# A change to a kernel

A Trainium2 kernel in raw Bass. Each change is traced through the code before it is run; then its result is given, and at the end why.

## The inputs

From the reference program:

~~~python
kernel_name = 'mk_xattn_seq_d2_seqx_r8_058e45'
~~~

The reference program's inputs, by name, type and shape:

~~~text
x: float32 [8, 256, 128]
ctx_1024: float32 [8, 512, 128]
mask_BxS2_bf1: bool [8, 512]
L0_xattn_swq: float32 [128, 128]
L0_xattn_sbq: float32 [128]
L0_xattn_swk: float32 [128, 128]
L0_xattn_sbk: float32 [128]
L0_xattn_swv: float32 [128, 128]
L0_xattn_sbv: float32 [128]
L0_xattn_swo: float32 [128, 128]
L0_xattn_sbo: float32 [128]
L0_xattn_cwq: float32 [128, 128]
L0_xattn_cbq: float32 [128]
L0_xattn_cwk: float32 [128, 128]
L0_xattn_cbk: float32 [128]
L0_xattn_cwv: float32 [128, 128]
L0_xattn_cbv: float32 [128]
L0_xattn_cwo: float32 [128, 128]
L0_xattn_cbo: float32 [128]
L0_xattn_w1: float32 [128, 512]
L0_xattn_b1: float32 [512]
L0_xattn_w2: float32 [512, 128]
L0_xattn_b2: float32 [128]
L0_xattn_g1: float32 [128]
L0_xattn_be1: float32 [128]
L0_xattn_g2: float32 [128]
L0_xattn_be2: float32 [128]
L0_xattn_g3: float32 [128]
L0_xattn_be3: float32 [128]
L1_xattn_Wq: float32 [128, 128]
L1_xattn_Wk: float32 [128, 128]
L1_xattn_Wv: float32 [128, 128]
L1_xattn_Wo: float32 [128, 128]
L1_xattn_g_q: float32 [128]
L1_xattn_g_c: float32 [128]
L1_xattn_g_out: float32 [128]
~~~

## The kernel

This version passes the check below. Parts that the changes do not touch are left out, as marked.

~~~python
from contextlib import ExitStack
import numpy as np
import concourse.bass as bass
from concourse import mybir
ALU = mybir.AluOpType
ACT = mybir.ActivationFunctionType
AX = mybir.AxisListType
F32 = mybir.dt.float32
BF16 = mybir.dt.bfloat16
U8 = mybir.dt.uint8
U32 = mybir.dt.uint32
B, LQ, LK, D, H, FF, WIN = 8, 256, 512, 128, 16, 512, 64
DH = D // H
P = 128
QT = LQ // P
CT_N = LK // P
BLK = WIN
NBLK = LQ // BLK
PAD = BLK
SCALE = float(DH) ** -0.5
NEG = -1.0e30
CAP = 1.0e20
TINY = 1.0e-30
LN_EPS, RMS_EPS = 1e-5, 1e-6
QUADS = H // 4
PAIRS = (3, 2, 1)
NG = sum(PAIRS)
HALF = P // 2
LOCAL = H // 2
ROW_X = DH * NG
ROW_0 = ROW_X + 3
ROW_M = HALF - 3
STACKS = 3
KEYS = (LQ, LK, LK)
TILES = (QUADS, H, H)
MAXT = (QT * QUADS, QT * H, QT * H)
UNITS = 3 * B
class Unit:
    def __init__(self, index):
        self.index = index
        self.stage, self.batch = divmod(index, B)
        self.parity, self.stack = index % 2, index % STACKS
def unit(index):
    return Unit(index) if 0 <= index < UNITS else None
ACT_SMALL = ("XC", "Q", "K", "V", "A", "T", "H")
DVE_SMALL = ("B", "M0", "M1", "D", "O", "F")
FIRST_STEP = "XC Q K"
SECOND_STEP = "XC Q K X X V M0 X X B"
SELF = "S XC B3 S raw Q M1 K X D P0 X A S P1 X M0 O S X V P2"
LAST_SELF = ("X S XC X B3 X S raw Q X M1 D X P0 X K X S A X X P1 X S X M0 X O X X V X P2 X")
CROSS_FFN = ("X S XC X S B3 X S raw Q X S K M1 X H P0a X S D X P0b F X S X S A P1a X S sq0 O X S P1b X S V sq1 X S "
             "M0 P2a X S T sq2 X S P2b X S S P3a S")
CROSS = ("X S XC X S B3 X S raw Q X S K M1 X S P0a X S D X S P0b X S A P1a X S O X S P1b X S V sq0 X S M0 P2a "
         "X S sq1 X S P2b X S T sq2 X S P3a")
LAST_STEP = "B3 raw D A O"
ALL = (0, 1, 2, 3)
SQUARES_OF = {"sq0": (0, 1), "sq1": (2, 3), "sq2": (4, 5)}
class Step:
    def __init__(self, i):
        self.i = i
        self.main, self.nxt, self.n, self.ahead = unit(i), unit(i + 1), unit(i + 2), unit(i + 3)
        self.far = unit(i + 4)
        self.before, self.old = unit(i - 1), unit(i - 2)
        self.ffn, self.ffn_old = (u if u is not None and u.stage == 1 else None for u in (unit(i - 2), unit(i - 3)))
        self.items = [item for item in self.all_items() if item[1] is not None]
    def order(self):
        if self.i < 0:
            return FIRST_STEP if self.i == -2 else SECOND_STEP
        if self.main is None:
            return LAST_STEP
        if self.main.stage == 0:
            return SELF if self.nxt.stage == 0 else LAST_SELF
        return CROSS_FFN if self.ffn_old is not None else CROSS
    def unit_of(self, name):
        if name in ("XC", "Q", "K"):
            return self.n
        if name in ("V", "M0"):
            return self.nxt
        if name == "M1":
            return self.main
        if name in ("D", "A", "O"):
            return self.before
        if name == "B":
            return unit(0)
        return self.ffn if name == "T" else self.ffn_old
    def all_items(self):
        tile = pair = 0
        for name in self.order().split():
# ... lines 89 to 104 left out
            else:
                yield "act" if name in ACT_SMALL else "dve", self.unit_of(name), name
STEPS = [Step(i) for i in range(-2, UNITS + 1)]
def ring_places():
    act, dve = {}, {}
    for s in STEPS:
        for kind, u, what in s.items:
            if kind == "scores":
                act["S", u.index, what] = len(act)
            elif kind == "maxima":
                dve["X", u.index, 2 * what] = len(dve)
                dve["X", u.index, 2 * what + 1] = len(dve)
            elif kind == "act":
                act[what, u.index] = len(act)
            elif kind == "dve":
                dve[what, u.index] = len(dve)
    return act, dve
ACT_AT, DVE_AT = ring_places()
ACT_RING, DVE_RING = 2, 3
def values_before(u, quad=0, chunk=0):
    done = sum(4 if i < B else 8 for i in range(u.index))
    return done + (quad if u.stage == 0 else 2 * quad + chunk // 2)
def values_after(u):
    return values_before(u) + (4 if u.stage == 0 else 8)
STACK_LOADS = 16 * 4
def mask_loads(u):
    return 32 * ((u.index - u.stack) // STACKS - (2 * B + (u.stack - 2 * B) % STACKS - u.stack) // STACKS + 1)
def two_layer_kernel(nc, a, out):
    with ExitStack() as ctx:
        def sb(name, shape, dt=F32):
            return ctx.enter_context(nc.sbuf_tensor(name, shape, dt))
        def sem(name):
            return ctx.enter_context(nc.semaphore(name))
        aps = ctx.enter_context(nc.psum_tensor("aps", [P, ACT_RING, 1024], F32))
        dps = ctx.enter_context(nc.psum_tensor("dps", [P, DVE_RING, 512], F32))
        pv = ctx.enter_context(nc.psum_tensor("pv", [P, 512], F32))
# ... lines 141 to 162 left out
        nsq, nsum, nms, nrs = sb("nsq", [P, D]), sb("nsum", [P, 6]), sb("nms", [P, 6]), sb("nrs", [P, 6])
        minushalf, spare = sb("minushalf", [P, 8]), sb("spare", [P, 8])
        x2, x2b = sb("x2", [P, QT, D]), [sb(f"x2b{i}", [P, QT, D]) for i in range(2)]
        x2T = sb("x2T", [P, LQ])
        hT = sb("hT", [P, FF // P, LQ])
        class Norm:
            def __init__(self, name):
                self.y, self.z, self.zg = (sb(name + end, [P, QT, D]) for end in ("_y", "_z", "_zg"))
                self.bst, self.bag = sb(name + "_bst", [P, QT, 6]), sb(name + "_bag", [P, QT, 2])
                self.sq, self.ysum = sb(name + "_sq", [P, D]), sb(name + "_ysum", [P, QT])
                self.ms, self.rs = sb(name + "_ms", [P, QT]), sb(name + "_rs", [P, QT])
                self.summed, self.stats = sem(name + "_summed"), sem(name + "_stats")
                self.root, self.normed, self.scaled = sem(name + "_root"), sem(name + "_normed"), sem(name + "_scaled")
        attn_norm, ffn_norm = Norm("attn"), Norm("ffn")
        ident = sb("ident", [P, P])
        identb = sb("identb", [P, P], BF16)
# ... lines 179 to 193 left out
        b2b = rows[:, 2, :]
        gam = [rows[:, 3 + i, :] for i in range(4)]
        bet = [rows[:, 7 + i, :] for i in range(3)]
        kmu = sb("kmu", [B, LK], U8)
        kmask = sb("kmask", [B, LK], BF16)
        qd = nc.dram_tensor("q_parts", [P, NG, LQ], BF16).ap()
        kd = nc.dram_tensor("k_parts", [P, NG, LK], BF16).ap()
        kmd = nc.dram_tensor("key_mask_rows", [B, LK], BF16).ap()
        qd_rows = qd.rearrange("(h d) g q -> (d g) h q", d=DH)
        kd_rows = kd.rearrange("(h d) g q -> (d g) h q", d=DH)
        x_first, win_loaded, first_loaded = sem("x_first"), sem("win_loaded"), sem("first_loaded")
        masks_loaded, ffn_loaded = sem("masks_loaded"), sem("ffn_loaded")
        consts_loaded, x_loaded = sem("consts_loaded"), sem("x_loaded")
        stack_zeroed = [sem(f"stack_zeroed{i}") for i in range(STACKS)]
        stack_rows = [sem(f"stack_rows{i}") for i in range(STACKS)]
        mask_rows = [sem(f"mask_rows{i}") for i in range(STACKS)]
        zeros_loaded = [sem(f"zeros_loaded{i}") for i in range(STACKS)]
        mask_loaded, mask_made, mask_stored = sem("mask_loaded"), sem("mask_made"), sem("mask_stored")
        zero_set, pads_set, values_set, power_set = sem("zero_set"), sem("pads_set"), sem("values_set"), sem("power_set")
        split_set = sem("split_set")
        qk_weights, v_weights, bias_cols, bias_made = (sem("qk_weights"), sem("v_weights"), sem("bias_cols"),
                                                       sem("bias_made"))
        ctx_loaded = [sem("ctx_loaded0"), sem("ctx_loaded1")]
        squares_summed, means_made, inputs_normed = sem("squares_summed"), sem("means_made"), sem("inputs_normed")
        act_filled, act_emptied = sem("act_filled"), sem("act_emptied")
        dve_filled, dve_emptied = sem("dve_filled"), sem("dve_emptied")
        q_steps, k_steps = sem("q_steps"), sem("k_steps")
        q_stored, k_stored = sem("q_stored"), sem("k_stored")
        stacks_loaded = sem("stacks_loaded")
        m_steps = [sem("m_steps0"), sem("m_steps1")]
        mrows_loaded = [sem("mrows_loaded0"), sem("mrows_loaded1")]
        pv_done, raw_copied = sem("pv_done"), sem("raw_copied")
        den_steps = sem("den_steps")
        xb_ready, x_ready, x2_steps = sem("xb_ready"), sem("x_ready"), sem("x2_steps")
        out_stored = sem("out_stored")
        waits_passed = sem("waits_passed")
        SQUARES = QT + CT_N
        def alone(eng):
            eng.sem_inc(waits_passed, 1)
        def rows_in(g, first, last):
            return slice(HALF * g + first, HALF * g + last)
        def halves(t):
            return t.rearrange("p t (g l) -> p t g l", g=2)
        def by_halves(weights):
            return weights.rearrange("p (a b e) -> p b a e", b=2, e=2 * DH)
        def as_halves(weights):
            return weights.rearrange("p (b a e) -> p b a e", b=2, a=QUADS)
        def ctx_loads(u):
            return 16 * ((u.index - B) // 2 + 1)
        def in_cross(u):
            return u.index - B
        def in_last(u):
            return u.index - 2 * B
        def load_rows(eng):
            for g in range(2):
                eng.dma_start(kst[0][rows_in(g, ROW_M, HALF), :, :], a["c_ones"][:, 0:LOCAL, :]
                              ).then_inc(stack_rows[0], 16)
                eng.dma_start(qst[0][rows_in(g, ROW_X, ROW_0), :, :], a["c_ones"][:, 0:LOCAL, 0:LQ]
                              ).then_inc(stack_rows[0], 16)
                slopes = a["c_slopes"].rearrange("r (a b c) k -> r a b c k", b=2, c=2)
                for c in range(2):
                    eng.dma_start(kst[0][rows_in(g, ROW_X, ROW_0), :, PAD:PAD + LQ].rearrange(
# ... lines 256 to 261 left out
        def copy_rows(eng, i):
            for g in range(2):
                eng.dma_start(kst[i][rows_in(g, ROW_X, HALF), :, :], kst[0][rows_in(g, ROW_X, HALF), :, :]
                              ).then_inc(stack_rows[i], 16)
                eng.dma_start(qst[i][rows_in(g, ROW_X, ROW_0), :, :], qst[0][rows_in(g, ROW_X, ROW_0), :, :]
                              ).then_inc(stack_rows[i], 16)
        block = ctx.enter_context(nc.Block())
        def const_loads():
            yield wo[:, :, :], a["w_out"]
            yield rows[:, :, :], a["vectors"].rearrange("(o v) d -> o v d", o=1).to_broadcast([P, 10, D])
            yield pick[:, :], a["c_pick"]
        FIRST = 16 * 3
        CONSTS = 16 * len(list(const_loads()))
        STACK_ROWS = (16 * 10, 16 * 4, 16 * 4)
        @block.sync
        def _(sp):
# ... lines 278 to 287 left out
            def load_context(u):
                if u.index >= B + 2:
                    if u.stage == 1 or u.index - 2 < 2 * B:
                        sp.wait_ge(act_filled, ACT_AT["XC", u.index - 2] + 1)
                    else:
                        sp.wait_ge(inputs_normed, in_last(u) - 1)
                sp.dma_start(cin[u.parity][:, :, :], a["ctx_1024"][u.batch].rearrange("(t p) d -> p t d", p=P)
                             ).then_inc(ctx_loaded[u.parity], 16)
            def store_q(n):
                if n.index > 0:
                    sp.wait_ge(stacks_loaded, STACK_LOADS * n.index)
                sp.wait_ge(q_steps, 3 * n.index + 3)
                at = 0
                for count in PAIRS:
                    sp.dma_start(qd[:, at:at + count, :], qs[:, 0:count, :]).then_inc(q_stored, 16)
                    at += count
            def store_k(n):
                nk = KEYS[n.stage]
                sp.wait_ge(k_steps, 3 * n.index + 3)
                at = 0
                for part, count in enumerate(PAIRS):
                    sp.dma_start(kd[:, at:at + count, 0:nk], ks[:, part:part + 1, 0:nk].to_broadcast([P, count, nk])
                                 ).then_inc(k_stored, 16)
                    at += count
            def load_mask(n):
                if n.index >= STACKS:
                    old = unit(n.index - STACKS)
                    sp.wait_ge(act_filled, ACT_AT["S", old.index, TILES[old.stage] - 1] + 1)
                for g in range(2):
                    extra = kst[n.stack][rows_in(g, ROW_X, ROW_0), :, :]
                    if n.stage == 1 and n.batch < STACKS:
                        sp.dma_start(extra, a["c_zeros"]).then_inc(zeros_loaded[n.stack], 16)
                    elif n.stage == 2:
                        src = kmd[n.batch].rearrange("(o p k) -> o p k", o=1, p=1)
                        sp.dma_start(extra[0:1, :, :], src.to_broadcast([1, LOCAL, LK])
                                     ).then_inc(mask_rows[n.stack], 16)
            def load_stacks(n):
                nk = KEYS[n.stage]
                col = PAD if n.stage == 0 else 0
                k, q = kst[n.stack], qst[n.stack]
                if n.index < STACKS:
                    sp.wait_ge(stack_rows[n.stack], STACK_ROWS[n.stack])
                sp.wait_ge(q_stored, 48 * n.index + 48)
                for g in range(2):
                    sp.dma_start(q[rows_in(g, 0, ROW_X), :, :], qd_rows[:, LOCAL * g:LOCAL * g + LOCAL, :]
                                 ).then_inc(stacks_loaded, 16)
                sp.wait_ge(k_stored, 48 * n.index + 48)
                for g in range(2):
                    sp.dma_start(k[rows_in(g, 0, ROW_X), :, col:col + nk],
                                 kd_rows[:, LOCAL * g:LOCAL * g + LOCAL, 0:nk]).then_inc(stacks_loaded, 16)
            def store_out(u):
                sp.wait_ge(attn_norm.scaled, u.index + 1)
                sp.dma_start(out[u.batch].rearrange("(t p) d -> p t d", p=P), attn_norm.zg[:, :, :]
                             ).then_inc(out_stored, 16)
            def load_maxima(u, half):
                mine = slice(LOCAL // 2 * half, LOCAL // 2 * half + LOCAL // 2)
                sp.wait_ge(dve_emptied, DVE_AT[f"M{half}", u.index] + 1)
                for g in range(2):
                    sp.dma_start(qst[u.stack][rows_in(g, ROW_M, HALF), mine, :], mT[half][12 * g:12 * g + 12, :]
                                 ).then_inc(mrows_loaded[half], 16)
            for s in STEPS:
# ... lines 349 to 354 left out
                if s.i == 0:
                    sp.dma_start(w1[:, :], a["L0_xattn_w1"]).then_inc(ffn_loaded, 16)
                    sp.dma_start(w2[:, :, :], a["L0_xattn_w2"].rearrange("(f p) d -> p f d", p=P)
                                 ).then_inc(ffn_loaded, 16)
                    sp.dma_start(kmu[:, :], a["mask_BxS2_bf1"]).then_inc(mask_loaded, 16)
                if s.i == 2:
                    sp.wait_ge(mask_made, 1)
                    sp.dma_start(kmd, kmask[:, :]).then_inc(mask_stored, 16)
                if s.main is not None:
                    load_maxima(s.main, 1)
                if s.far is not None and s.far.stage > 0:
                    load_context(s.far)
                if s.n is not None:
                    if s.n.index == 2 * B:
                        sp.wait_ge(mask_stored, 16)
                    load_mask(s.n)
                    store_q(s.n)
                    store_k(s.n)
                early = s.i == -2 or s.i >= B
                if s.n is not None and early:
                    load_stacks(s.n)
                if s.nxt is not None:
                    load_maxima(s.nxt, 0)
                if s.n is not None and not early:
                    load_stacks(s.n)
                if s.old is not None and s.old.stage == 2:
                    store_out(s.old)
            store_out(unit(UNITS - 1))
            sp.wait_ge(out_stored, 16 * B)
        @block.tensor
        def _(pe):
            pe.wait_ge(x_first, 32)
            def act_entry(*key):
                at = ACT_AT[key]
                if at >= ACT_RING:
                    pe.wait_ge(act_emptied, at - ACT_RING + 1)
                return aps[:, at % ACT_RING, :]
            def dve_entry(*key):
                at = DVE_AT[key]
                if at >= DVE_RING:
                    pe.wait_ge(dve_emptied, at - DVE_RING + 1)
                return dps[:, at % DVE_RING, :]
            def one_hot(g):
                return identb[rows_in(g, 0, HALF), HALF * g:HALF * g + BLK]
            def scores(u, t):
                if t % (TILES[u.stage] // 2) == 0:
                    pe.wait_ge(mrows_loaded[t // (TILES[u.stage] // 2)], 32 * u.index + 32)
                dst = act_entry("S", u.index, t)
                k, q = kst[u.stack], qst[u.stack]
                if u.stage == 0:
                    for g in range(2):
                        nc.tensor.matmul(dst[:, 512 * g:512 * g + 512].rearrange("p (c q) -> p c q", q=BLK),
                                         band[rows_in(g, 0, HALF), :],
                                         one_hot(g).rearrange("p (o q) -> p o q", o=1).to_broadcast([BLK, 8, BLK]),
                                         start=True, stop=False, skip_group_check=True)
                    for j in range(2):
                        for c in range(NBLK):
# ... lines 412 to 427 left out
            def max_scores(u, n):
                if n == 0:
# ... lines 430 to 434 left out
                    if u.index == 0:
                        pe.wait_ge(masks_loaded, 32)
                    if u.stage == 1 and u.batch < STACKS:
                        pe.wait_ge(zeros_loaded[u.stack], 32)
                tile, four = n // 2 % QT, n // 4
# ... lines 440 to 484 left out
            def act_small(name, u):
# ... lines 486 to 488 left out
                if name == "XC":
# ... lines 490 to 496 left out
                    for t in range(QT):
                        src = xn[:, t, :] if s == 2 else xs[:, u.batch, t, :]
                        mm = nc.tensor.transpose(dst[:, t * P:(t + 1) * P], src, ident[:, :])
                    if s > 0:
# ... lines 501 to 503 left out
                elif name == "Q":
                    pe.wait_ge(act_emptied, ACT_AT["XC", u.index] + 1)
                    if u.batch == 0:
                        pe.wait_ge(qk_weights, 2 * s + 1)
                    mm = nc.tensor.matmul(dst[:, 0:LQ], w[f"q{s}"], x[:, PAD:], start=True, stop=True)
                elif name == "K":
                    pe.wait_ge(act_emptied, ACT_AT["XC", u.index] + 1)
                    if u.batch == 0:
                        pe.wait_ge(qk_weights, 2 * s + 2)
                    mm = nc.tensor.matmul(dst[:, 0:KEYS[s]], w[f"k{s}"], x[:, PAD:] if s == 0 else ct,
                                          start=True, stop=True)
                elif name == "V":
                    if u.index == 0:
                        pe.wait_ge(win_loaded, 16)
                        pe.wait_ge(pads_set, 2)
                    if u.batch == 0 and s == 2:
                        pe.wait_ge(v_weights, 1)
                    pe.wait_ge(act_emptied, ACT_AT["XC", u.index] + 1)
# ... lines 522 to 532 left out
                elif name == "H":
                    pe.wait_ge(act_emptied, ACT_AT["T", u.index] + 1)
                    if u.batch == 0:
                        pe.wait_ge(ffn_loaded, 32)
                    for f in range(FF // P):
# ... lines 538 to 574 left out
            for s in STEPS:
                for kind, u, what in s.items:
# ... lines 577 to 580 left out
                    elif kind == "values":
                        weighted_values(u, *what)
                    elif kind == "act":
                        act_small(what, u)
                    elif kind == "dve":
                        dve_small(what, u)
        @block.scalar
        def _(act):
            act.dma_start(identb[:, :], a["c_identb"]).then_inc(masks_loaded, 16)
            act.dma_start(band[:, :], a["c_mask_q"][:, 1, :]).then_inc(masks_loaded, 16)
            act.wait_ge(power_set, 1)
            nc.scalar.copy(spare[:, :], minushalf[:, :])
            for dst, src in const_loads():
                act.dma_start(dst, src).then_inc(consts_loaded, 16)
            def entry(*key):
                act.wait_ge(act_filled, ACT_AT[key] + 1)
                return aps[:, ACT_AT[key] % ACT_RING, :]
            def exponentials(u, t):
                src = entry("S", u.index, t)
                quad, part = (t, 0) if u.stage == 0 else (t // 4, t % 4)
                if part % 2 == 0 and u.index > 0:
                    old = unit(u.index - 1)
                    act.wait_ge(pv_done, values_before(old, quad, 0 if old.stage == 0 else 2 if u.stage == 0 else part) + 1)
                nc.scalar.activation(probs[:, quad, part * 1024:(part + 1) * 1024], src, ACT.Exp, scale=SCALE
                                     ).then_inc(act_emptied, 1)
            def take(name, u):
                s = u.stage
                src = entry(name, u.index)
                if name == "XC":
                    n = LQ if s == 0 else LQ + LK
                    nc.scalar.copy(xc[u.parity][:, PAD:PAD + n], src[:, 0:n]).then_inc(act_emptied, 1)
                elif name in ("Q", "K"):
                    n = LQ if name == "Q" else KEYS[s]
                    dst, parts, steps, stored = (qf, qs, q_steps, q_stored) if name == "Q" else (kf, ks, k_steps, k_stored)
                    if u.index == 0:
                        act.wait_ge(first_loaded, FIRST)
                    if u.index > 0:
                        act.wait_ge(steps, 3 * u.index)
                        act.wait_ge(stored, 48 * u.index)
                    for to in (dst[:, 0:n], parts[:, 0, 0:n]):
                        if s == 2:
                            ins = nc.scalar.copy(to, src[:, 0:n])
                        else:
                            col = 2 * s + (name == "K")
                            ins = nc.scalar.activation(to, src[:, 0:n], ACT.Identity, bias=qk_cols[:, col:col + 1])
                    ins.then_inc(act_emptied, 1)
                elif name == "V":
                    if u.index < 2:
                        act.wait_ge(values_set, 2)
                    else:
                        act.wait_ge(pv_done, values_after(unit(u.index - 2)))
                    for gg in range(2):
                        first = 4 * gg
                        ins = nc.scalar.copy(
                            vp[u.parity][:, :, :, :].rearrange("p c (r h) e -> p (c r) h e", r=2)
                            [:, :, first:first + 4, 16 * gg:16 * gg + DH],
                            src[:, 0:512].rearrange("p (c r h d) -> p (c r) h d", c=4, r=2, d=DH)
                            [:, :, first:first + 4, :])
                    ins.then_inc(act_emptied, 1)
                elif name == "A":
                    if u.index > 0:
                        act.wait_ge(dve_filled, DVE_AT["O", u.index - 1] + 1)
                    nc.scalar.copy(attT[:, :], src[:, 0:LQ]).then_inc(act_emptied, 1)
                elif name == "T":
                    nc.scalar.copy(x2T[:, :], src[:, 0:LQ]).then_inc(act_emptied, 1)
                elif name == "H":
                    if u.batch > 0:
                        act.wait_ge(dve_filled, DVE_AT["F", u.index - 1] + 1)
                    for f in range(FF // P):
                        ins = nc.scalar.activation(hT[:, f, :], src[:, f * LQ:(f + 1) * LQ], ACT.Gelu,
                                                   bias=cols[:, 6 + f:7 + f])
                    ins.then_inc(act_emptied, 1)
            def copy_raw(u):
                act.wait_ge(pv_done, values_after(u))
                if u.index > 0:
                    act.wait_ge(dve_filled, DVE_AT["D", u.index - 1] + 1)
                nc.scalar.copy(raw[:, :], pv[:, :]).then_inc(raw_copied, 1)
            def square_inputs(u, which):
                if which[0] == 0:
                    act.wait_ge(x_ready, u.index - B + 1)
                    act.wait_ge(ctx_loaded[u.parity], ctx_loads(u))
                    if u.batch > 0:
                        act.wait_ge(means_made, 2 * in_last(u))
                for k in which:
                    src = xs[:, u.batch, k, :] if k < QT else cin[u.parity][:, k - QT, :]
                    if in_last(u) * SQUARES + k > 0:
                        act.wait_ge(squares_summed, in_last(u) * SQUARES + k)
                    nc.scalar.activation(nsq[:, :], src, ACT.Square, accum_out=nsum[:, k:k + 1]
                                         ).then_inc(squares_summed, 1)
            for s in STEPS:
                for kind, u, what in s.items:
                    if kind == "scores":
                        exponentials(u, what)
                    elif kind == "act":
                        take(what, u)
                    elif kind == "raw":
                        copy_raw(u)
                    elif kind == "squares":
                        square_inputs(u, what)
        @block.vector
        def _(dve):
            nc.vector.memset(minushalf[:, :], -0.5).then_inc(power_set, 1)
            nc.vector.memset(zero[:, :], 0.0).then_inc(zero_set, 1)
            nc.vector.memset(kst[2][:, :, :].bitcast(U32), 0).then_inc(stack_zeroed[2], 1)
            nc.vector.memset(qst[2][:, :, :].bitcast(U32), 0).then_inc(stack_zeroed[2], 1)
            dve.wait_ge(win_loaded, 16)
            for s in range(3):
                if s == 2:
                    dve.wait_ge(first_loaded, FIRST)
                for i, n in enumerate("qk"):
                    dst, src = as_halves(w[n + str(s)]), by_halves(win[:, 3 * s + i, :])
                    if s == 2:
                        ins = nc.vector.tensor_scalar(dst, src, cols[:, 4 + i:5 + i], None, ALU.mult)
                    else:
                        ins = nc.vector.tensor_copy(dst, src)
                    ins.then_inc(qk_weights, 1)
            nc.vector.tensor_scalar(w["v2"], win[:, 8, :], cols[:, 5:6], None, ALU.mult).then_inc(v_weights, 1)
            for i in range(2):
                nc.vector.memset(xc[i][:, 0:PAD], 0.0).then_inc(pads_set, 1)
            dve.wait_ge(zero_set, 1)
            for s in range(2):
                nc.vector.tensor_scalar(bvb[:, s, :], zero[:, :], cols[:, 10 + s:11 + s], None, ALU.add
                                        ).then_inc(bias_cols, 1)
            for i in range(2):
                nc.vector.memset(vp[i][:, :, :, :], 0.0).then_inc(zero_set, 1)
            for i in range(2):
                dve.wait_ge(zero_set, 2 + i)
                for gg in range(2):
                    for r in range(2):
                        heads = slice(4 * (2 * r + gg), 4 * (2 * r + gg) + 4)
                        ins = nc.vector.memset(vp[i][:, :, heads, 16 * gg + DH:16 * gg + 2 * DH], 1.0)
                ins.then_inc(values_set, 1)
            def make_key_mask():
                dve.wait_ge(mask_loaded, 16)
                nc.vector.tensor_scalar(kmask[:, :], kmu[:, :], -NEG, NEG, ALU.mult, ALU.add).then_inc(mask_made, 1)
            def entry(*key):
                dve.wait_ge(dve_filled, DVE_AT[key] + 1)
                return dps[:, DVE_AT[key] % DVE_RING, :]
            def maximum(u, n):
                src = entry("X", u.index, n)
                half = n // (MAXT[u.stage] // 2)
                if n % (MAXT[u.stage] // 2) == 0 and u.index > 0:
                    dve.wait_ge(m_steps[half], 5 * u.index)
                g, tile = n % 2, n // 2 % QT
                if u.stage == 0:
                    at = 8 * half + 4 * g
                    ins = nc.vector.tensor_reduce(negmax[:, tile, at:at + 4], src.rearrange("p (h k) -> p h k", h=4),
                                                  AX.X, ALU.max, negate=True)
                else:
                    at = 8 * half + 4 * g + n // 4 % 4
                    ins = nc.vector.tensor_reduce(negmax[:, tile, at:at + 1], src, AX.X, ALU.max, negate=True)
                ins.then_inc(dve_emptied, 1)
            def take(name, u):
                s = u.stage
                src = entry(name, u.index)
                if name == "B":
                    dve.wait_ge(consts_loaded, CONSTS)
                    nc.vector.tensor_tensor(bo2[0][:, :], src[:, 0:D], bob[0], ALU.add).then_inc(bias_made, 1)
                    nc.vector.tensor_tensor(bo2[1][:, :], src[:, D:2 * D], bob[1], ALU.add).then_inc(dve_emptied, 1)
                elif name == "D":
                    both = src[:, 0:4 * 72].rearrange("p (g c) -> p g c", g=4)
                    nc.vector.tensor_scalar(den[:, :, :], both[:, :, 64:72], TINY, None, ALU.max).then_inc(den_steps, 1)
                    dve.wait_ge(den_steps, 2 * u.index + 1)
                    nc.vector.reciprocal(rden[:, :, :], den[:, :, :]).then_inc(den_steps, 1)
                    dve.wait_ge(den_steps, 2 * u.index + 2)
                    if u.index > 0:
                        dve.wait_ge(act_filled, ACT_AT["A", u.index - 1] + 1)
                    nc.vector.tensor_tensor(
                        att[:, :, :].rearrange("p t (r h d) -> p (t r) h d", r=2, d=DH),
                        both[:, :, 0:64].rearrange("p g (h d) -> p g h d", d=DH),
                        rden[:, :, :].rearrange("p g (h o) -> p g h o", o=1).to_broadcast([P, 4, 8, DH]),
                        ALU.mult).then_inc(dve_emptied, 1)
                elif name in ("M0", "M1"):
                    half = int(name[1])
                    if u.index > 0:
                        dve.wait_ge(mrows_loaded[half], 32 * u.index)
                    nc.vector.tensor_copy(mT[half][:, :], src.bitcast(BF16)[0:3 * H // 2, 0:LQ]).then_inc(dve_emptied, 1)
                elif name in ("O", "F"):
                    chain, other = (attn_norm, xb) if name == "O" else (ffn_norm, x2b[u.parity])
                    count = u.index if name == "O" else in_cross(u)
                    if name == "O":
                        dve.wait_ge(xb_ready, u.index + 1)
                    else:
                        dve.wait_ge(x2_steps, 2 * in_cross(u) + 2)
                    if count > 0:
                        dve.wait_ge(chain.scaled, count)
                        alone(dve)
                    nc.vector.tensor_tensor(chain.y[:, :, :].rearrange("p t d -> p (t d)"), src[:, 0:QT * D],
                                            other[:, :, :].rearrange("p t d -> p (t d)"), ALU.add
                                            ).then_inc(dve_emptied, 1)
                    dve.wait_ge(dve_emptied, DVE_AT[name, u.index] + 1)
                    for t in range(QT):
                        if s == 2:
                            nc.vector.tensor_tensor_reduce(chain.sq[:, :], chain.y[:, t, :], chain.y[:, t, :], 1.0, 0.0,
                                                           ALU.mult, ALU.add, chain.ysum[:, t:t + 1]
                                                           ).then_inc(chain.stats, 1)
                            if t < QT - 1:
                                dve.wait_ge(chain.stats, QT * count + t + 1)
                        else:
                            nc.vector.bn_stats(chain.bst[:, t, :], chain.y[:, t, :]).then_inc(chain.summed, 1)
                    if s < 2:
                        for t in range(QT):
                            dve.wait_ge(chain.summed, QT * count + t + 1)
                            alone(dve)
                            nc.vector.bn_aggr(chain.bag[:, t, :], chain.bst[:, t, :]).then_inc(chain.stats, 1)
            for s in STEPS:
                if s.i == 1:
                    make_key_mask()
                for kind, u, what in s.items:
                    if kind == "maxima":
                        maximum(u, 2 * what)
                        maximum(u, 2 * what + 1)
                    elif kind == "dve":
                        take(what, u)
        @block.gpsimd
        def _(pool):
            for i in range(2):
                nc.gpsimd.memset(kst[i][:, :, :].bitcast(U32), 0).then_inc(stack_zeroed[i], 1)
                nc.gpsimd.memset(qst[i][:, :, :].bitcast(U32), 0).then_inc(stack_zeroed[i], 1)
            for i in range(2):
                nc.gpsimd.memset(msplit[i][:, :, :], 0.0).then_inc(split_set, 1)
            pool.wait_ge(split_set, 2)
            pool.wait_ge(power_set, 1)
            def rows_of(t):
                return t.rearrange("p (o d) -> p o d", o=1).to_broadcast([P, QT, D])
            def split_maxima(u, half):
                steps, cap, rest = m_steps[half], halves(mcap[half][:, :, :]), halves(mrest[half][:, :, :])
                last = MAXT[u.stage] // 2 * (half + 1) - 1
                pool.wait_ge(dve_emptied, DVE_AT["X", u.index, last] + 1)
                if u.index > 0:
                    pool.wait_ge(dve_filled, DVE_AT[f"M{half}", u.index - 1] + 1)
                alone(pool)
                src = halves(negmax[:, :, H // 2 * half:H // 2 * (half + 1)])
                parts = msplit[half][:, :, 0:3 * H // 2].rearrange("p t (g i l) -> p t g i l", g=2, i=3)
                part = [parts[:, :, :, i, :] for i in range(3)]
                nc.gpsimd.tensor_scalar(cap, src, CAP, None, ALU.min).then_inc(steps, 1)
                nc.gpsimd.tensor_scalar(part[0], src, CAP, None, ALU.min).then_inc(steps, 1)
                pool.wait_ge(steps, 5 * u.index + 2)
                nc.gpsimd.tensor_tensor(rest, cap, part[0], ALU.subtract).then_inc(steps, 1)
                nc.gpsimd.tensor_tensor(part[1], cap, part[0], ALU.subtract).then_inc(steps, 1)
                pool.wait_ge(steps, 5 * u.index + 4)
                nc.gpsimd.tensor_tensor(part[2], rest, part[1], ALU.subtract).then_inc(steps, 1)
            def norm_inputs(u):
                pool.wait_ge(squares_summed, SQUARES * (in_last(u) + 1))
                alone(pool)
                nc.gpsimd.tensor_scalar(nms[:, :], nsum[:, :], 1.0 / D, RMS_EPS, ALU.mult, ALU.add
                                        ).then_inc(means_made, 1)
                pool.wait_ge(means_made, 2 * in_last(u) + 1)
                nc.gpsimd.tensor_tensor(nrs[:, :], nms[:, :], minushalf[:, 0:SQUARES], ALU.pow
                                        ).then_inc(means_made, 1)
                pool.wait_ge(means_made, 2 * in_last(u) + 2)
                pool.wait_ge(act_filled, ACT_AT["XC", u.index - 1] + 1)
                alone(pool)
                r = nrs[:, :].rearrange("p (t o) -> p t o", o=1).to_broadcast([P, SQUARES, D])
                nc.gpsimd.tensor_tensor(xn[:, :, :], xs[:, u.batch, :, :], r[:, 0:QT, :], ALU.mult)
                nc.gpsimd.tensor_tensor(cn[:, :, :], cin[u.parity][:, :, :], r[:, QT:, :], ALU.mult
                                        ).then_inc(inputs_normed, 1)
            def split(u, src, rest, parts, n, name, steps):
                pool.wait_ge(act_emptied, ACT_AT[name, u.index] + 1)
                nc.gpsimd.tensor_tensor(rest[:, 0:n], src[:, 0:n], parts[:, 0, 0:n], ALU.subtract).then_inc(steps, 1)
                nc.gpsimd.tensor_tensor(parts[:, 1, 0:n], src[:, 0:n], parts[:, 0, 0:n], ALU.subtract
                                        ).then_inc(steps, 1)
                pool.wait_ge(steps, 3 * u.index + 2)
                nc.gpsimd.tensor_tensor(parts[:, 2, 0:n], rest[:, 0:n], parts[:, 1, 0:n], ALU.subtract
                                        ).then_inc(steps, 1)
            def residual(u):
# ... lines 847 to 852 left out
                if u.stage > 0:
                    pool.wait_ge(x_ready, u.index - B + 1)
                alone(pool)
                if u.stage < 2:
                    ins = nc.gpsimd.tensor_tensor(xb[:, :, :], xs[:, u.batch, :, :], rows_of(bo2[u.stage][:, :]),
                                                  ALU.add)
                else:
                    ins = nc.gpsimd.tensor_copy(xb[:, :, :], xs[:, u.batch, :, :])
                ins.then_inc(xb_ready, 1)
            def root(chain, u, count):
                pool.wait_ge(chain.stats, QT * count + QT)
                alone(pool)
                if u.stage == 2:
                    nc.gpsimd.tensor_scalar(chain.ms[:, :], chain.ysum[:, :], 1.0 / D, RMS_EPS, ALU.mult, ALU.add
                                            ).then_inc(chain.root, 1)
                else:
                    src = chain.bag[:, :, 1:2].rearrange("p t o -> p (t o)")
                    nc.gpsimd.tensor_scalar(chain.ms[:, :], src, LN_EPS, None, ALU.add).then_inc(chain.root, 1)
                pool.wait_ge(chain.root, 2 * count + 1)
                nc.gpsimd.tensor_tensor(chain.rs[:, :], chain.ms[:, :], minushalf[:, 0:QT], ALU.pow
                                        ).then_inc(chain.root, 1)
                pool.wait_ge(chain.root, 2 * count + 2)
            def layer_norm(chain, u, count, g, dst, ready):
                root(chain, u, count)
                for t in range(QT):
                    nc.gpsimd.tensor_scalar(chain.z[:, t, :], chain.y[:, t, :], chain.bag[:, t, 0:1],
                                            chain.rs[:, t:t + 1], ALU.subtract, ALU.mult).then_inc(chain.normed, 1)
                pool.wait_ge(chain.normed, QT * count + QT)
                nc.gpsimd.tensor_tensor(chain.zg[:, :, :], chain.z[:, :, :], rows_of(gam[g]), ALU.mult
                                        ).then_inc(chain.scaled, 1)
                pool.wait_ge(chain.scaled, count + 1)
                nc.gpsimd.tensor_tensor(dst[:, :, :], chain.zg[:, :, :], rows_of(bet[g]), ALU.add
                                        ).then_inc(ready, 1)
            def finish_attention(u):
                chain = attn_norm
                if u.stage == 2:
                    if u.batch > 0:
                        pool.wait_ge(out_stored, 16 * u.batch)
                    root(chain, u, u.index)
                    for t in range(QT):
                        nc.gpsimd.tensor_scalar(chain.z[:, t, :], chain.y[:, t, :], chain.rs[:, t:t + 1], None,
                                                ALU.mult).then_inc(chain.normed, 1)
                    pool.wait_ge(chain.normed, QT * u.index + QT)
                    nc.gpsimd.tensor_tensor(chain.zg[:, :, :], chain.z[:, :, :], rows_of(gam[3]), ALU.mult
                                            ).then_inc(chain.scaled, 1)
                elif u.stage == 0:
                    layer_norm(chain, u, u.index, 0, xs[:, u.batch, :, :], x_ready)
                else:
                    if u.batch > 0:
                        pool.wait_ge(act_filled, ACT_AT["T", u.index - 1] + 1)
                    if u.batch > 1:
                        pool.wait_ge(dve_emptied, DVE_AT["F", u.index - 2] + 1)
                    layer_norm(chain, u, u.index, 1, x2, x2_steps)
                    pool.wait_ge(x2_steps, 2 * in_cross(u) + 1)
                    nc.gpsimd.tensor_tensor(x2b[u.parity][:, :, :], x2[:, :, :], rows_of(b2b), ALU.add).then_inc(x2_steps, 1)
            for s in STEPS:
                if s.main is not None:
                    split_maxima(s.main, 1)
                if s.before is not None:
                    residual(s.before)
                if s.n is not None:
                    split(s.n, qf, qr, qs, LQ, "Q", q_steps)
                    split(s.n, kf, kr, ks, KEYS[s.n.stage], "K", k_steps)
                late = s.main is not None and s.main.stage == 0
                if s.old is not None and not late:
                    finish_attention(s.old)
                if s.nxt is not None:
                    split_maxima(s.nxt, 0)
                if s.old is not None and late:
                    finish_attention(s.old)
                if s.ahead is not None and s.ahead.stage == 2:
                    norm_inputs(s.ahead)
                if s.ffn_old is not None:
                    layer_norm(ffn_norm, s.ffn_old, in_cross(s.ffn_old), 2, xs[:, s.ffn_old.batch, :, :], x_ready)
            finish_attention(unit(UNITS - 1))
def shape_constants():
    bf = np.dtype("bfloat16")
    c = {}
    c["c_ident"] = np.eye(P, dtype=np.float32)
    c["c_identb"] = np.eye(P, dtype=np.float32).astype(bf)
    j = np.arange(2 * BLK)[:, None]
    i = np.arange(BLK)[None, :]
    band = (j <= i + BLK) & (j > i)
    first = band & (j >= BLK)
    c["c_mask_t"] = np.where(np.concatenate([first] + [band] * (NBLK - 1), 1), 0.0, NEG).astype(bf)
    c["c_mask_q"] = np.where(np.stack([np.concatenate([first.T, band.T]), np.concatenate([band.T, band.T])], 1),
                             0.0, NEG).astype(bf)
    pick = np.zeros((P, 72), np.float32)
    for gg in range(2):
        for j4 in range(4):
            for d in range(DH):
                pick[32 * j4 + 16 * gg + d, DH * (4 * gg + j4) + d] = 1.0
            pick[32 * j4 + 16 * gg + DH, 64 + 4 * gg + j4] = 1.0
    c["c_pick"] = pick
    slope = 2.0 ** (-8.0 * np.arange(1, H + 1) / H)
    place = np.arange(PAD + LQ) - (PAD + LQ) // 2
    rest = (slope[:, None] * place[None, :] / SCALE)
    parts = []
    for _ in range(3):
        parts.append(rest.astype(bf))
        rest = rest - parts[-1].astype(np.float64)
    c["c_slopes"] = np.stack(parts)
    c["c_ones"] = np.ones((3, H, LK), bf)
    c["c_zeros"] = np.zeros((3, H // 2, LK), bf)
    return c
def kernel(**inputs):
# ... lines 959 to 963 left out
    def take(*names):
        return [np.asarray(given.pop(n)) for n in names]
# ... lines 966 to 977 left out
    for name, value in given.items():
        value = np.ascontiguousarray(value)
        arrays[f"in_{name}_dram"] = value
        args[name] = nc.dram_tensor(f"in_{name}_dram", value.shape, _mybir.dt.from_np(value.dtype),
                                    kind="ExternalInput").ap()
    out = nc.dram_tensor("out_0_dram", (B, LQ, D), F32, kind="ExternalOutput").ap()
# ... lines 984 to 987 left out
~~~

## The check

Each version is built for the chip and then run in the instruction-level simulator with its race detector on. The run must end, and the outputs must be finite and agree with the reference within bounds. A version can fail by a data race, a semaphore race, a deadlock, NaN or inf, wrong values, a read of memory that it has not written, or a refusal by the build. The simulator fills memory that was never written with NaN and refuses most reads of bytes that still belong to an earlier tile. The race detector takes semaphore waits and drains, with what follows from them, as order. Queue order serves between TensorE's matmuls and transposes, except in the row-tile case below; on another engine it does not order a compute instruction's write after an earlier compute instruction's read, whatever the distance. It also counts as data races, when nothing orders them, two engines on one PSUM bank and 32-partition quadrant, reads included; two matmuls from different row tiles of one tiling mode into one bank and quadrant; and two Pool instructions in which different Q7 cores both read or both write the same 16 partitions, the cores being counted from each operand's start partition. A wait on an engine's compute instruction covers its earlier compute instructions. Most reads of SBUF or PSUM bytes last written under another tensor's name are refused, padding included.

## Change 1, to the kernel above

~~~diff
--- before.py
+++ after.py
@@ -225,7 +225,8 @@
         pv_done, raw_copied = sem("pv_done"), sem("raw_copied")
         den_steps = sem("den_steps")
         xb_ready, x_ready, x2_steps = sem("xb_ready"), sem("x_ready"), sem("x2_steps")
-        out_stored = sem("out_stored")
+        out_stored, last_stored = sem("out_stored"), sem("last_stored")
+        last_root, last_powered, last_scaled = sem("last_root"), sem("last_powered"), sem("last_scaled")
         waits_passed = sem("waits_passed")
         SQUARES = QT + CT_N
         def alone(eng):
@@ -379,8 +380,11 @@
                     load_stacks(s.n)
                 if s.old is not None and s.old.stage == 2:
                     store_out(s.old)
-            store_out(unit(UNITS - 1))
+            sp.wait_ge(last_scaled, 1)
+            sp.dma_start(out[B - 1].rearrange("(t p) d -> p t d", p=P)[:, 0, :], attn_norm.zg[:, 0, :]
+                         ).then_inc(out_stored, 16)
             sp.wait_ge(out_stored, 16 * B)
+            sp.wait_ge(last_stored, 16)
         @block.tensor
         def _(pe):
             pe.wait_ge(x_first, 32)
@@ -677,6 +681,9 @@
                         copy_raw(u)
                     elif kind == "squares":
                         square_inputs(u, what)
+            act.wait_ge(last_scaled, QT)
+            act.dma_start(out[B - 1].rearrange("(t p) d -> p t d", p=P)[:, 1, :], attn_norm.zg[:, 1, :]
+                          ).then_inc(last_stored, 16)
         @block.vector
         def _(dve):
             nc.vector.memset(minushalf[:, :], -0.5).then_inc(power_set, 1)
@@ -730,6 +737,17 @@
                     at = 8 * half + 4 * g + n // 4 % 4
                     ins = nc.vector.tensor_reduce(negmax[:, tile, at:at + 1], src, AX.X, ALU.max, negate=True)
                 ins.then_inc(dve_emptied, 1)
+            def normalise_last(u):
+                chain = attn_norm
+                dve.wait_ge(chain.stats, QT * u.index + QT)
+                nc.vector.tensor_scalar(chain.ms[:, :], chain.ysum[:, :], 1.0 / D, RMS_EPS, ALU.mult, ALU.add
+                                        ).then_inc(last_root, 1)
+                dve.wait_ge(last_powered, 1)
+                dve.wait_ge(out_stored, 16 * u.batch)
+                alone(dve)
+                for t in range(QT):
+                    nc.vector.scalar_tensor_tensor(chain.zg[:, t, :], chain.y[:, t, :], chain.rs[:, t:t + 1], gam[3],
+                                                   ALU.mult, ALU.mult).then_inc(last_scaled, 1)
             def take(name, u):
                 s = u.stage
                 src = entry(name, u.index)
@@ -778,6 +796,8 @@
                                 dve.wait_ge(chain.stats, QT * count + t + 1)
                         else:
                             nc.vector.bn_stats(chain.bst[:, t, :], chain.y[:, t, :]).then_inc(chain.summed, 1)
+                    if u.index == UNITS - 1:
+                        normalise_last(u)
                     if s < 2:
                         for t in range(QT):
                             dve.wait_ge(chain.summed, QT * count + t + 1)
@@ -924,7 +944,6 @@
                     norm_inputs(s.ahead)
                 if s.ffn_old is not None:
                     layer_norm(ffn_norm, s.ffn_old, in_cross(s.ffn_old), 2, xs[:, s.ffn_old.batch, :, :], x_ready)
-            finish_attention(unit(UNITS - 1))
 def shape_constants():
     bf = np.dtype("bfloat16")
     c = {}
~~~

### Trace

1. Hunks in order.
 - Semaphores: adds `last_stored`, `last_root`, `last_powered`, `last_scaled`.
 - SP tail: `store_out(unit(UNITS - 1))` becomes a wait on `last_scaled` >= 1, a DMA of `attn_norm.zg[:, 0, :]` into `out[B - 1]` raising `out_stored`, and a new wait on `last_stored` >= 16.
 - ACT tail: waits `last_scaled` >= QT, then a DMA of `attn_norm.zg[:, 1, :]` raising `last_stored`.
 - Vector: new `normalise_last`, touching `chain.ms`, `chain.ysum`, `chain.rs`, `chain.y`, `chain.zg` and `gam[3]`, with `last_root`, `last_powered`, `out_stored` and `last_scaled`.
 - Vector `take`: calls it when `u.index == UNITS - 1`.
 - Pool tail: removes `finish_attention(unit(UNITS - 1))`.

2. Reaching the call. UNITS is 24, so the unit is 23, with stage 2, batch 7. `LAST_STEP` is "B3 raw D A O" at step 24, where `before` is unit 23, so `take("O", unit 23)` runs on Vector. With s == 2 the loop issues two `tensor_tensor_reduce` instructions, each raising `chain.stats`. The call follows that loop. The later `if s < 2` block is skipped.

3. First wait: `dve.wait_ge(chain.stats, QT * u.index + QT)` is 2 * 23 + 2 = 48. Each unit raises `stats` twice: by `bn_aggr` in stages 0 and 1, by the reduction in stage 2. That gives 24 * 2 = 48, so the wait is met and both `ysum` columns are complete before the `tensor_scalar` reads them.

4. Does the Vector write of `chain.ms` race with Pool? Pool's last writer and reader of `ms` is `root` for unit 22, inside `finish_attention(unit 22)` (step 24, `s.old`). Vector's "O" for unit 23 has `count` = 23 and runs `dve.wait_ge(chain.scaled, count)`. Unit 22's `scaled` increment is the 23rd, and a wait on an engine's compute instruction covers its earlier compute instructions, so the `pow` that read `ms` is behind it. Nothing overlaps here.

5. That `tensor_scalar` raises `last_root` to 1. Which line waits for `last_root`? The SP tail waits on `last_scaled`, `out_stored` and `last_stored`. The ACT tail waits on `last_scaled`. Vector waits on `last_powered`. The Pool hunk adds no line at all. So `last_root` has no waiter.

6. The next line is `dve.wait_ge(last_powered, 1)`. Which instruction raises `last_powered`? In the diff the name stands in two places: its creation, and this wait. No `.then_inc(last_powered, ...)` and no `sem_inc` on it appears. Could a left-out line of the kernel hold it? The name is created by this change, so the earlier text could not use it. Could the diff hold an unseen insertion? The hunk offsets are 0, +1, +4, +7, +18 and +20 at the starts. The growths are +1, +3, +3, +11, +2, then -1, which match those starts exactly, so no added lines lie between hunks.

7. What Pool does at the end: the loop over STEPS ends with step 24. There `s.main` is None, `residual(unit 23)` runs, `late` is False, and `finish_attention(unit 22)` runs. `s.nxt`, `s.n` and `s.ahead` are None. `s.ffn_old` is unit 21 only if its stage were 1, and it is 2, so it is None. Pool's program then ends. Its old `root` for unit 23, which did the `ALU.pow` into `chain.rs`, went away with the removed call. So no engine computes unit 23's `rs`, and nothing signals it.

8. Following the block: `last_powered` stays at 0, so Vector stops before both `scalar_tensor_tensor` instructions. `last_scaled` stays at 0. SP issues `store_out(unit 22)`, whose wait for `scaled` >= 23 is met, and then stops at `sp.wait_ge(last_scaled, 1)`. ACT finishes its items and stops at `act.wait_ge(last_scaled, QT)`, needing 2. TensorE can finish, since its final entries need only earlier slots, ACT's copies and Vector's completed "D". Three queues wait for ever, on every schedule.

9. Remaining places, as if the wait were met. `dve.wait_ge(out_stored, 16 * u.batch)` is 112. Stage 2 batches 0 to 6 are stored by SP before its tail, giving 7 * 16 = 112, and the tail's DMA cannot start before `last_scaled` >= 1. So only those seven can meet it, and the earlier read of `zg` by unit 22's store would be complete before the overwrite.

10. Would the tail counts close? `out_stored` would reach 112 + 16 = 128 = 16 * B, and `last_stored` 16. SP takes t = 0 after the first increment and ACT takes t = 1 after the second, with disjoint halves of `zg` and of `out`. These close.

11. Operand legality of `scalar_tensor_tensor`: `y`, `zg` and `gam[3]` are SBUF tensors on 128 partitions from partition 0, with each [P, 128] slice matching, and the pointer scalar `rs[:, t:t + 1]` is [P, 1]. Both tensor inputs start in the same quadrant, so the Vector-engine hazard in the Trainium skill (VectorE: DVE Perf Modes) for inputs in different quadrants does not apply. `gam[3]` comes from `rows`, loaded under `consts_loaded`, which Vector awaited in "B". `D` is 128, so `1.0 / D` is the proper mean factor. Nothing refuses the build. Four more semaphores are a small growth.

12. Anything earlier that would fail before the stop? Vector's added `tensor_scalar` is the only new access executed. It reads `ysum`, covered by step 3, and writes `ms`, covered by step 4. No race, unwritten read or NaN precedes the hang. Step 7's missing `rs` would give wrong numbers, but the wait stops execution before they are read.

13. Weighing: the certain fault is `dve.wait_ge(last_powered, 1)` with no increment, reached at the tail on every schedule. The stale `rs` ranks behind it, being masked. The left-out lines do not bear on a new semaphore name. The forecast is that the run will not end: Vector, SP and ACT will wait for ever.

Verdict before the run: it deadlocks (chance of passing: 2 in 100).

### Result

The version deadlocked.

~~~text
DeadlockException: Deadlock detected!
simulate(): machine quiescent with 5 timeline(s) still parked — deadlock:
  Core 0: DVE is stuck at I-10656 (EventSemaphore, just before kernel.py:749): last_powered (Sem168) is 0 and must be >= 1. Nothing found on this core adds to it.
  Core 0: ACT is stuck at I-8702 (DMACopy, kernel.py:685): last_scaled (Sem169) is 0 and must be >= 2. DVE I-10657 (TensorScalarPtr, kernel.py:749) would add 1, but comes 1 instruction after I-10656, where DVE is stuck; 1 more instruction would add to it.
  Core 0: PL is stuck at I-11964 (EventSemaphore, just after kernel.py:916): barrier_Pool_Activation_PE_DVE_SP_gather (Sem96) is 1 and must be >= 4. ACT I-11955 (Drain, just after kernel.py:685) would add 1, but comes 2 instructions after I-8702, where ACT is stuck; 2 more instructions would add to it.
  Core 0: PE is stuck at I-11958 (EventSemaphore, just after kernel.py:564): barrier_Pool_Activation_PE_DVE_SP_release (Sem97) is 0 and must be >= 1. PL I-11965 (EventSemaphore) would add 4, but comes 1 instruction after I-11964, where PL is stuck.
  Core 0: SP is stuck at I-680 (DMACopy, kernel.py:384): last_scaled (Sem169) is 0 and must be >= 1. DVE I-10657 (TensorScalarPtr, kernel.py:749) would add 1, but comes 1 instruction after I-10656, where DVE is stuck; 1 more instruction would add to it.
~~~

## Trying a fix

Steps 6 and 7 found this fault: DVE is stuck because `last_powered` (Sem168) is 0 and must be >= 1, with nothing adding to it. The repair must supply Pool's `ALU.pow` into `attn_norm.rs`, waiting on `last_root` and raising `last_powered`, at Pool's tail.

~~~diff
--- before.py
+++ after.py
@@ -945,4 +945,7 @@
                 if s.ffn_old is not None:
                     layer_norm(ffn_norm, s.ffn_old, in_cross(s.ffn_old), 2, xs[:, s.ffn_old.batch, :, :], x_ready)
+            pool.wait_ge(last_root, 1)
+            nc.gpsimd.tensor_tensor(attn_norm.rs[:, :], attn_norm.ms[:, :], minushalf[:, 0:QT], ALU.pow
+                                    ).then_inc(last_powered, 1)
 def shape_constants():
     bf = np.dtype("bfloat16")
~~~

Vector's `ms` raises `last_root`, Pool's power then fills `rs` and raises `last_powered`, and Vector can raise `last_scaled` to 2 for both stores. Unit 22's reads of `rs` finished before Pool passed its `chain.normed` wait, so the overwrite is ordered. The remaining risk lies in the Vector and store code that the hang hid, chiefly the two `scalar_tensor_tensor` instructions; their operands, counts and `out_stored` wait at 112 appear sound. Chance of passing: 92 in 100.

The patched version passed the check.

The run confirms that all queues now finish and that the outputs agree, including the two `scalar_tensor_tensor` instructions and both tail stores, which the hang had hidden. It was not run on a chip. The patch cures the fault with one wait and one instruction, and both are needed: it gives up neither the Vector tail nor the split store.

## Why change 1 failed

The deciding rule is in the code: a wait for at least a count is passed only if issued instructions raise the semaphore that far, and a name's creation does not.

Before the change these lines were protected because `root` held both halves on one engine: Pool raised `chain.root` with the `pow` and then waited on that same semaphore.

A chip would be harmed too (not run), since the Trainium skill's page on debugging hangs lists unsatisfiable semaphore waits as a cause.

The trace in hindsight. The forecast was right. Step 6 decided it, finding `last_powered` only at its creation and its wait; step 7 named the removed Pool work.

Step 8 is false in "Three queues wait for ever": the message counts 5 parked timelines, with Pool and TensorE held at the closing barrier. Step 13 repeats the short list with "Vector, SP and ACT will wait for ever".

Step 8's claim that TensorE can finish rested on `act_small`, partly left out, and `dve_small`, not printed at all. The message bears out that it reached the barrier, and also that ACT reached its tail DMA.

The second fault named, the missing `rs` for unit 23, is absent from the patched version, whose `pow` writes it. Steps 9 to 11, on the code after the wait, fit that version's pass.

To carry over. When a change moves the tail of a computation to another engine and splits it with new semaphores, find for each new wait the instruction that raises that semaphore, and for each removed call the engine that now computes each of its values that is still read.
